# A change to a kernel

A Trainium2 kernel in raw Bass. Each change is traced through the code before it is run; then its result is given, and at the end why.

## The inputs

From the reference program:

~~~python
kernel_name = 'mk_adaln_ffn_d2_seqx_r4_a8d453'
~~~

The reference program's inputs, by name, type and shape:

~~~text
x: float32 [16, 256, 256]
cond_1024: float32 [16, 256]
L0_cond_router_W: float32 [512, 8]
L0_cond_router_bias: float32 [8]
L0_cond_w1: float32 [256, 512]
L0_cond_w3: float32 [256, 512]
L0_cond_w2: float32 [512, 256]
L0_cond_W1e: float32 [8, 256, 256]
L0_cond_W2e: float32 [8, 256, 256]
L0_ffn_gamma: float32 [256]
L0_ffn_beta: float32 [256]
L0_ffn_w_q: float32 [2048, 256]
L0_ffn_keys: float32 [8, 64, 2, 128]
L0_ffn_key_in: float32 [4096, 256]
L0_ffn_key_out: float32 [4096, 256]
L1_cond_Wx: float32 [256, 1024]
L1_cond_Wh: float32 [256, 1024]
L1_cond_b: float32 [1024]
L1_ffn_ln1_g: float32 [256]
L1_ffn_ln1_b: float32 [256]
L1_ffn_w_qkv: float32 [256, 768]
L1_ffn_b_qkv: float32 [768]
L1_ffn_w_o: float32 [256, 256]
L1_ffn_b_o: float32 [256]
L1_ffn_ln2_g: float32 [256]
L1_ffn_ln2_b: float32 [256]
L1_ffn_gate_w: float32 [256, 8]
L1_ffn_gate_b: float32 [8]
L1_ffn_W1: float32 [8, 256, 1024]
L1_ffn_b1: float32 [8, 1024]
L1_ffn_W2: float32 [8, 1024, 256]
L1_ffn_b2: float32 [8, 256]
~~~

## The kernel

This version passes the check below. Parts that the changes do not touch are left out, as marked.

~~~python
import concourse.bass as bass
from concourse import mybir
from contextlib import ExitStack
NB, T, D = 16, 256, 256
N = NB * T
class Program:
    def __init__(self, nc, ctx):
        self.nc, self.ctx = nc, ctx
        self.q = {k: [] for k in ("tensor", "vector", "scalar", "gpsimd", "sync")}
        self.sem = {k: ctx.enter_context(nc.semaphore("s_" + k)) for k in self.q}
        self.count = {k: 0 for k in self.q}
        self.seen = {k: {} for k in self.q}
# ... lines 13 to 15 left out
    def wait(self, eng, after):
        for tok in after:
            if tok is None:
                continue
            sem, v = tok
            if self.seen[eng].get(id(sem), 0) < v:
                self.seen[eng][id(sem)] = v
                self.q[eng].append(lambda e, sem=sem, v=v: e.wait_ge(sem, v))
    def op(self, eng, f, *after, sig=True):
        self.wait(eng, after)
        if not sig:
            self.q[eng].append(f)
            return None
        self.count[eng] += 1
        s = self.sem[eng]
        self.q[eng].append(lambda e: f(e).then_inc(s, 1))
        return (s, self.count[eng])
    def new_sem(self, name):
        s = self.ctx.enter_context(self.nc.semaphore(name))
        self.dma_count[id(s)] = 0
        self.dsems.append(s)
        return s
    def dma(self, eng, out, in_, sem, *after):
        self.wait(eng, after)
        self.dma_count[id(sem)] += 16
        self.q[eng].append(lambda e: e.dma_start(out, in_).then_inc(sem, 16))
        return (sem, self.dma_count[id(sem)])
# ... lines 43 to 52 left out
        self.t, self.words, self.at = t, words, 0
    def take(self, *dims, dt=None):
        n = 1
        for d in dims:
            n *= d
        half = dt is not None and mybir.dt.size(dt) == 2
        w = (n + 1) // 2 if half else n
        w = (w + 7) // 8 * 8
        v = self.t[:, self.at:self.at + w]
        self.at += w
        assert self.at <= self.words, (self.at, self.words)
        if dt is not None:
            v = v.bitcast(dt)
        v = v[:, 0:n]
        if len(dims) == 2:
            v = v.rearrange("p (a b) -> p a b", a=dims[0])
        elif len(dims) == 3:
            v = v.rearrange("p (a b c) -> p a b c", a=dims[0], b=dims[1])
        elif len(dims) == 4:
            v = v.rearrange("p (a b c d) -> p a b c d", a=dims[0], b=dims[1], c=dims[2])
        return v
def build(nc, I, out, dbg=None):
    f32, f16, u32 = mybir.dt.float32, mybir.dt.float16, mybir.dt.uint32
    ALU, ACT, AX = mybir.AluOpType, mybir.ActivationFunctionType, mybir.AxisListType
    WORDS = 53200
    ctx = ExitStack()
    with ctx:
        P = Program(nc, ctx)
        arena = Arena(ctx.enter_context(nc.sbuf_tensor("arena", [128, WORDS], f32)), WORDS)
        ps = ctx.enter_context(nc.psum_tensor("ps", [128, 4096], f32))
        x1d = nc.dram_tensor("x1_scratch", [T, NB, D], f32, kind="Internal").ap()
        x2d = nc.dram_tensor("x2_scratch", [32, 128, D], f32, kind="Internal").ap()
        xsd = nc.dram_tensor("xs_scratch", [9216, D], f32, kind="Internal").ap()
        ysd = nc.dram_tensor("ys_scratch", [9216, D], f32, kind="Internal").ap()
        op, dma = P.op, P.dma
        take = arena.take
        def take_at(at, *dims, dt=None):
            keep, arena.at = arena.at, at
            v = take(*dims, dt=dt)
            arena.at = keep
            return v
        def bank(b, n=1):
            return ps[:, 512 * b:512 * (b + n)]
        free = [()] * 8
        def mm(o, l, r, start, stop, *after, sig=False):
            return op("tensor", lambda e: e.matmul(o, l, r, start=start, stop=stop), *after, sig=sig)
        def tr(o, i, *after, sig=False):
            return op("tensor", lambda e: e.transpose(o, i, ident), *after, sig=sig)
        def act(o, i, fn, *after, bias=0.0, scale=1.0, acc=None):
            if acc is None:
                return op("scalar", lambda e: e.activation(o, i, fn, bias=bias, scale=scale), *after)
            return op("scalar", lambda e: e.activation(o, i, fn, bias=bias, scale=scale, accum_out=acc), *after)
        def tt(o, a, b, alu, *after):
            return op("vector", lambda e: e.tensor_tensor(o, a, b, alu), *after)
        def ts(o, a, s1, s2, o0, o1, *after):
            if o1 is None:
                return op("vector", lambda e: e.tensor_scalar(o, a, s1, None, o0), *after)
            return op("vector", lambda e: e.tensor_scalar(o, a, s1, s2, o0, o1), *after)
        def stt(o, a, s, b, o0, o1, *after):
            return op("vector", lambda e: e.scalar_tensor_tensor(o, a, s, b, o0, o1), *after)
        def cp(o, i, *after):
            return op("vector", lambda e: e.tensor_copy(o, i), *after)
        def red(o, i, alu, *after, neg=False):
            return op("vector", lambda e: e.tensor_reduce(o, i, AX.X, alu, negate=neg), *after)
        def mx8(o, i, *after):
            return op("vector", lambda e: e.max(o, i), *after)
        def ix8(o, m, v, *after):
            return op("vector", lambda e: e.max_index(o, m, v), *after)
        def recip(o, i, *after):
            return op("vector", lambda e: e.reciprocal(o, i), *after)
        def load(tile, name, *after, eng="sync"):
            s = P.new_sem("l_" + name)
            return dma(eng, tile, I[name], s, *after)
        def barrier():
            toks = [(P.sem[k], P.count[k]) for k in P.q if P.count[k]]
            for k in P.q:
                P.wait(k, toks)
        ident = take(128)
        t_id = load(ident, "ident")
        iota8 = take(8)
        t_i8 = load(iota8, "iota8")
# ... lines 134 to 270 stand in the diff
        ba = take(2)
        gb = [load(ga, "gamma"), load(ba, "beta")]
        mv = take(2, 2)
        t = cp(mv, mv0, t)
        a_, b_ = take(2), take(2)
        t = act(a_, mv[:, :, 1], ACT.Sqrt, t, t_eps, bias=epst)
        t = recip(a_, a_, t)
        t = tt(a_, a_, ga, ALU.mult, t, *gb)
        t = tt(b_, mv[:, :, 0], a_, ALU.mult, t)
        t_ab = tt(b_, ba, b_, ALU.subtract, t)
        if dbg:
            s = P.new_sem("dbg0")
            dma("sync", dbg["xcT"], xcT, s)
        if dbg and dbg.get('upto') == 1:
            return finish()
        bf16 = mybir.dt.bfloat16
        Kc = take(2, 1024)
        Wx = take(2, 1024)
        W3 = take(3, 2, 1024, dt=bf16)
        lb = take(8)
        h0 = take(2, 16)
        mark = arena.at
        wq, kT, Wh = take(16, 256), take(16, 64), take(2, 1024)
        wr_ = take(2, 1024)
        t_k = [load(wq, "wq"), load(kT, "keysT")]
        t_wx = [load(Wx, "Wx"), load(Wh, "Wh"), load(lb, "lb"), load(h0, "h0T")]
        for c in range(2):
            for g in range(16):
                b = 2 * c + g // 8
                t = mm(bank(b)[:, 64 * (g % 8):64 * (g % 8) + 64], wq[:, g, 128 * c:128 * c + 128], kT[:, g, :],
                       True, True, *t_k, sig=(g % 8 == 7))
                if g % 8 == 7:
                    t_Kc = cp(Kc[:, c, 512 * (g // 8):512 * (g // 8) + 512], bank(b), t)
        t = ts(Wx[:, :, 768:1024], Wx[:, :, 768:1024], 2.0, None, ALU.mult, None, *t_wx)
        t = ts(lb[:, 6:8], lb[:, 6:8], 2.0, None, ALU.mult, None, t)
        t = ts(Wh[:, :, 0:768], Wh[:, :, 0:768], 0.5, None, ALU.mult, None, t)
        t = cp(W3[:, 0], Wh, t)
        t = tt(wr_, Wh, W3[:, 0], ALU.subtract, t)
        t = cp(W3[:, 1], wr_, t)
        t_W3 = tt(W3[:, 2], wr_, W3[:, 1], ALU.subtract, t)
        t_h0 = ts(h0, h0, 2.0, None, ALU.mult, None, t)
        barrier()
        arena.at = mark
# ... lines 314 to 318 left out
        X = take(128, 64, dt=f16)
# ... lines 320 to 338 left out
        s_xr = [P.new_sem(f"xr{i}") for i in range(2)]
        s_x1 = [P.new_sem(f"x1{i}") for i in range(2)]
        t_c = op("vector", lambda e: e.memset(cst, 0.0))
        barrier()
        free = [()] * 8
        V = {"X_read": None, "G": [None] * 16, "out": [None] * 16, "xW": [None, None], "xW_read": [None, None],
# ... lines 345 to 365 left out
        def topk(blk):
# ... lines 367 to 371 left out
            for g in range(16):
                t2 = ix8(I8[:, g, :], S8[:, g, :], ps[:, 64 * g:64 * g + 64], t1)
# ... lines 374 to 384 left out
            t2 = t1
# ... lines 386 to 395 left out
            io = iota8.unsqueeze(1).to_broadcast([128, 64, 8])
# ... lines 397 to 407 left out
            t2 = red(ss, es, ALU.add, t_es)
            t2 = recip(ss, ss, t2)
            t2 = tt(es, es, ss.unsqueeze(2).to_broadcast([128, 8, 8]), ALU.mult, t2)
            V["Z"] = cp(Z[:, 2], dup(es.rearrange("p a b -> p (a b)")), t2)
        def ztrans():
            for i in range(3):
                t = tr(bank(0)[:, 128 * i:128 * i + 128], Z[:, i].rearrange("p a b -> p (a b)"), V["Z"], *free[0],
                       sig=(i == 2))
# ... lines 416 to 420 left out
            for i in range(4):
                t2 = ts(xh16[:, i], R3[:, 0], -32.0 * i, None, ALU.add, None, t1)
            t2 = cp(xl16, R3[:, 1], t1)
            t2 = cp(wv[:, 0], R3[:, 2], t1)
            V["sp"] = tt(wv[:, 1], R3[:, 2], wv[:, 0], ALU.subtract, t2)
        def xbuild():
            for i in range(4):
                t3 = tt(X[:, 32 * i:32 * i + 32, :], iot, xh16[:, i].unsqueeze(1).to_broadcast([128, 32, 64]),
                        ALU.is_equal, V["sp"], t_iot, V["X_read"])
                yield 1
            t3 = tt(Y12[:, 1], iot, xl16.unsqueeze(1).to_broadcast([128, 32, 64]), ALU.is_equal, V["sp"])
            yield 1
            for i in range(2):
                t3 = tt(Y12[:, i], Y12[:, 1], wv[:, i].unsqueeze(1).to_broadcast([128, 32, 64]), ALU.mult, t3)
# ... lines 435 to 449 left out
        def outmm(jp):
            for j in (2 * jp, 2 * jp + 1):
                t = mm(bank(7)[:, 0:256], G[:, j, :], kout[:, j, :], j == 0, j == 31, V["A"], t_kout, *free[7],
                       sig=(j % 2 == 1))
# ... lines 454 to 482 left out
        def split_h(src, n, after):
# ... lines 484 to 486 left out
            t2 = cp(h3[:, n, :, 1], hr, t)
# ... lines 488 to 581 left out
        for t_ in range(8 * NBLK - 16, 8 * NBLK - 8):
# ... lines 583 to 587 left out
        for t_ in range(8 * NBLK - 8, 8 * NBLK):
# ... lines 589 to 591 left out
        if dbg:
            dma("sync", dbg["hT"], xcT, P.new_sem("dbg1"))
        if dbg and dbg.get('upto') == 3:
            return finish()
        arena.at = after_a
        hall = take(32, 256)
# ... lines 598 to 605 left out
        t_g = [load(gw, "gate_w"), load(gb_, "gate_b")]
        lgt = take(32, 8)
        stt6, mv1, rstd = take(32, 6), take(32, 2), take(32)
        free = [()] * 8
        hT = xcT.rearrange("p c (t b) -> p c t b", b=16)
        for m in range(32):
            q, thf = m // 2, m % 2
            b = m % 4
            for c in range(2):
                t = tr(bank(b)[:, 128 * c:128 * c + 128], hT[:, c, 128 * thf:128 * thf + 128, q], *free[b],
                       sig=(c == 1))
# ... lines 617 to 623 left out
        arena_m = arena.at
# ... lines 625 to 629 left out
        NP = 4
# ... lines 631 to 635 left out
        on, oT = take(2, 256), take(2, 256)
# ... lines 637 to 639 left out
        s_i = [P.new_sem(f"xi{i}") for i in range(NXB)]
        s_o = [P.new_sem(f"xo{i}") for i in range(NXB)]
        t_xo = [None] * NXB
        free = [()] * 8
        R = {k: None for k in ("xh", "h1T", "kT", "on", "oT", "h2")}
# ... lines 645 to 687 left out
        def post(sq):
# ... lines 689 to 711 left out
            t_x = []
# ... lines 713 to 715 left out
            for j in range(2):
# ... lines 717 to 721 left out
                t2 = op("vector", lambda e, m=m: e.bn_stats(stt6[:, m], hall[:, m]), t1)
                t3 = tt(xb[x], xb[x], hall[:, m], ALU.add, t1, t_x[j])
# ... lines 724 to 729 left out
            for m in (2 * sq, 2 * sq + 1):
                t2 = ts(hall[:, m], hall[:, m], mv1[:, m, 0:1], rstd[:, m:m + 1], ALU.subtract, ALU.mult, t1)
# ... lines 732 to 752 left out
        t_e, t_pt, t_tr, t_pv = {}, {}, {}, {}
        def scores(n):
# ... lines 755 to 762 left out
            for hh in range(2):
                t2 = act(Pp[n % NP][:, hh], bank(b)[:, 256 * hh:256 * hh + 256], ACT.Exp, t1, t_tr.get(n - NP),
# ... lines 765 to 770 left out
        def transposes(n):
            b = 4 + n % 2
            for a in range(4):
                t = tr(bank(b)[:, 128 * a:128 * a + 128], Pp[n % NP][:, a // 2, 128 * (a % 2):128 * (a % 2) + 128], t_e[n],
                       *free[b], sig=(a == 3))
            t_tr[n] = t
            t_pt[n] = cp(PT[n % NP], bank(b).rearrange("p (a b) -> p a b", a=4), t, t_pv.get(n - NP))
            free[b] = (t_pt[n],)
        def values(n):
            sq, qb, p_ = n // 16, n // 8 % 2, n % 8
            i = sq % 2
            for a in range(4):
                h, kb = 2 * p_ + a // 2, a % 2
                t = mm(bank(6 + i)[:, 256 * qb + 16 * h:256 * qb + 16 * h + 16], PT[n % NP][:, a],
                       vv[i][:, kb, 16 * h:16 * h + 16], kb == 0, kb == 1, t_pt[n], Q["v"][i], *free[6 + i], sig=(a == 3))
# ... lines 786 to 788 left out
        for _ in pre(0):
# ... lines 790 to 792 left out
        for n in range(NU + 3):
            if n < NU:
                if n % 16 == 0:
                    for _ in gp:
                        pass
                    gp = pre(n // 16 + 1) if n // 16 < 15 else iter(())
                scores(n)
            if 2 <= n < NU + 2:
                transposes(n - 2)
            if n >= 3:
                values(n - 3)
                if (n - 3) % 16 == 15:
                    for _ in gq:
                        pass
                    gq = post((n - 3) // 16)
            next(gp, None)
            next(gq, None)
        for _ in gq:
            pass
        t_lg = Q["lg"]
        t_x2 = list(t_xo)
        for k in P.q:
            P.wait(k, t_x2)
# ... lines 816 to 822 stand in the diff
            t_w1 = dma("sync", Wr1[:, e], I["W1"][:, e].rearrange("p a b -> p (a b)"), s_w[0])
# ... lines 824 to 834 stand in the diff
        o1, o2, oo = take(32, 8), take(32, 8), take(32, 8)
        dd = take(32)
        cum, tot, pre_ = take(32, 8), take(32, 8), take(32, 8)
        cnt8, cntu, nb8, end8 = take(8), take(8, dt=u32), take(8), take(8)
        cmp_ = take(72, 8)
        sf = take(2, 32)
        eidf = take(72)
        assert arena.at <= after_a
        free = [()] * 8
        t = t_lg
        for m in range(32):
            t1 = mx8(mm8[:, m], lgt[:, m], t)
        for m in range(32):
            t2 = ix8(ii8[:, m], mm8[:, m], lgt[:, m], t1)
        t = cp(ii8f, ii8, t2)
# ... lines 850 to 897 stand in the diff
        arena.at = base
        Wb1, Wb2 = [take(2, 1024) for _ in range(2)], [take(8, 256) for _ in range(2)]
        assert arena.at <= after_a
        arena.at = after_a
        NX = 4
        xs = [take(256) for _ in range(NX)]
        hb = [take(2, 128) for _ in range(2)]
        hid = [take(8, 128) for _ in range(2)]
        yb = [take(256) for _ in range(NX)]
        bb1 = [take(8) for _ in range(2)]
        b2r = take(8, 256)
        assert arena.at <= after_a + 8192
        t_b2 = load(b2r, "b2")
        s_xs = [P.new_sem(f"xs{i}") for i in range(NX)]
        s_y = [P.new_sem(f"y{i}") for i in range(NX)]
        free = [()] * 8
        E = {"xs": {}, "xsr": [None] * NX, "w1": {}, "w2": {}, "w1r": [None, None], "w2r": [None, None], "br": [(), ()],
             "hb": {}, "hbr": [None, None], "hid": {}, "hidr": [None, None], "y": [None] * NX}
        def xs_load(n):
            E["xs"][n] = dma("sync", xs[n % NX], xsd[128 * n:128 * n + 128, :], s_xs[n % NX], E["xsr"][n % NX], t_sc)
        reg = {}
        def copy1(n):
            i = n % 2
            def first(e):
                reg[n] = e.value_load(eid[0:1, n:n + 1], min_val=0, max_val=7)
                return e.tensor_copy(Wb1[i].rearrange("p a b -> p (a b)").unsqueeze(1), Wr1[:, bass.ds(reg[n], 1)])
            op("vector", first, t_w1, t_eid, E["w1r"][i], *E["br"][i])
            E["w1"][n] = op("vector", lambda e: e.tensor_copy(bb1[i].unsqueeze(1), b1[:, bass.ds(reg[n], 1)]))
        def copy2(n):
            i = n % 2
            def second(e):
                r = e.value_load(eid[0:1, n:n + 1], min_val=0, max_val=7)
                return e.activation(Wb2[i].rearrange("p a b -> p (a b)").unsqueeze(1), Wr2[:, bass.ds(r, 1)], ACT.Copy)
            E["w2"][n] = op("scalar", second, t_w2, t_eid, E["w2r"][i])
        def head(n):
            i = n % 2
            for c in range(2):
                t = tr(bank(i)[:, 128 * c:128 * c + 128], xs[n % NX][:, 128 * c:128 * c + 128], E["xs"][n], *free[i],
                       sig=(c == 1))
            E["xsr"][n % NX] = t
            for c in range(2):
                E["hb"][n] = act(hb[i][:, c], bank(i)[:, 128 * c:128 * c + 128], ACT.Identity, t, E["hbr"][i],
                                 bias=lnp[:, 3, c:c + 1], scale=lnp[:, 2, c:c + 1])
            free[i] = (E["hb"][n],)
        def up(n):
            i = n % 2
            for f in range(8):
                b = 2 + 2 * i + f // 4
                o = bank(b)[:, 128 * (f % 4):128 * (f % 4) + 128]
                for k in range(2):
                    t = mm(o, Wb1[i][:, k, 128 * f:128 * f + 128], hb[i][:, k], k == 0, k == 1, E["w1"][n], E["hb"][n],
                           *free[b], sig=(k == 1))
                if f == 3:
                    for g in range(4):
                        t1 = ts(hid[i][:, g], bank(b)[:, 128 * g:128 * g + 128], bb1[i][:, g:g + 1], 0.0, ALU.add, ALU.max,
                                t, E["hidr"][i])
                    free[b] = (t1,)
                if f == 7:
                    for g in range(4):
                        t2 = act(hid[i][:, 4 + g], bank(b)[:, 128 * g:128 * g + 128], ACT.Relu, t, E["hidr"][i], E["w1"][n],
                                 bias=bb1[i][:, 4 + g:5 + g])
                    free[b] = (t2,)
            E["w1r"][i] = E["hbr"][i] = t
            E["br"][i] = (t1, t2)
            E["hid"][n] = (t1, t2)
        def down(n):
            i = n % 2
            o = bank(6 + i)[:, 0:256]
            for f in range(8):
                t = mm(o, hid[i][:, f], Wb2[i][:, f], f == 0, f == 7, *E["hid"][n], E["w2"][n], *free[6 + i], sig=(f == 7))
            E["w2r"][i] = E["hidr"][i] = t
            t = op("vector", lambda e: e.tensor_tensor(yb[n % NX].unsqueeze(1), o.unsqueeze(1), b2r[:, bass.ds(reg[n], 1)],
                                                       ALU.add), t, t_b2, E["y"][n % NX])
            free[6 + i] = (t,)
            E["y"][n % NX] = dma("sync", ysd[128 * n:128 * n + 128, :], yb[n % NX], s_y[n % NX], t)
        for n in range(3):
            xs_load(n)
        copy1(0)
        head(0)
        for n in range(NBK + 1):
            if n < NBK:
                if n + 1 < NBK:
                    head(n + 1)
                    copy1(n + 1)
                copy2(n)
                up(n)
            if n:
                down(n - 1)
# ... lines 986 to 1013 stand in the diff
    def kp(a, k):
        return np.ascontiguousarray(a.reshape(k, 128, *a.shape[1:]).swapaxes(0, 1))
    def rep(a):
        return np.ascontiguousarray(np.broadcast_to(a.reshape(1, -1), (128, a.size)))
    x = i["x"]
    cond = i["cond_1024"]
    cT = kp(np.ascontiguousarray(cond.T), 2)
    d = {
        "xT": kp(np.ascontiguousarray(x.transpose(2, 1, 0)).reshape(256, N), 2),
        "xtb": np.ascontiguousarray(x.transpose(1, 0, 2)).reshape(32, 128, 256),
        "condT": np.ascontiguousarray(np.tile(cT, (1, 1, 8))),
        "h0T": cT,
        "rW": kp(i["L0_cond_router_W"], 4),
        "rb": rep(i["L0_cond_router_bias"]),
        "w1": kp(i["L0_cond_w1"], 2), "w3": kp(i["L0_cond_w3"], 2), "w2": kp(i["L0_cond_w2"], 4),
        "W1e": np.ascontiguousarray(i["L0_cond_W1e"].reshape(8, 2, 128, 256).transpose(2, 0, 1, 3)),
        "W2e": np.ascontiguousarray(i["L0_cond_W2e"].reshape(8, 2, 128, 256).transpose(2, 0, 1, 3)),
        "gamma": np.ascontiguousarray(i["L0_ffn_gamma"].reshape(2, 128).T),
        "beta": np.ascontiguousarray(i["L0_ffn_beta"].reshape(2, 128).T),
        "wq": kp(i["L0_ffn_w_q"], 16),
# ... lines 1034 to 1046 left out
        "b1": np.ascontiguousarray(i["L1_ffn_b1"].reshape(8, 8, 128).transpose(2, 0, 1)),
# ... lines 1048 to 1050 left out
        "tri": np.triu(np.ones((128, 128), np.float32), 1),
        "iota72": np.tile(np.arange(72, dtype=np.float32), (128, 1)),
        "iota8": np.tile(np.arange(8, dtype=np.float32), (128, 1)),
# ... lines 1054 to 1071 left out
~~~

## The check

Each version is built for the chip and then run in the instruction-level simulator with its race detector on. The run must end, and the outputs must be finite and agree with the reference within bounds. A version can fail by a data race, a semaphore race, a deadlock, NaN or inf, wrong values, a read of memory that it has not written, or a refusal by the build. The simulator fills memory that was never written with NaN and refuses most reads of bytes that still belong to an earlier tile.

## Change 1, to the kernel above

~~~diff
--- before.py
+++ after.py
@@ -134,137 +134,256 @@
         epst = take(1)
         t_eps = op("vector", lambda e: e.memset(epst, 1e-5))
         base = arena.at
-        zt = take_at(WORDS - 2304, 2304)
-        t_z = op("gpsimd", lambda e: e.memset(zt, 0.0))
-        s_z = P.new_sem("zero")
-        for i in range(8):
-            t_zero = dma("scalar", xsd.rearrange("(p n) d -> p (n d)", p=128)[:, 2304 * i:2304 * i + 2304], zt, s_z, t_z)
         def finish():
             P.wait("sync", [(v, P.dma_count[id(v)]) for v in P.dsems])
             P.emit(ctx.enter_context(nc.Block()))
+        NBK = 72
+        tri, ones, i72 = take(128), take(128), take(72)
+        slot, g12, eid = take(2, 32, dt=u32), take(2, 32), take(72, dt=u32)
+        base = arena.at
         xcT = take(2, N)
         after_a = arena.at
-        xT = [take(2, 512) for _ in range(2)]
-        s_xT = [P.new_sem(f"xT{i}") for i in range(2)]
+        xT, xtok, sh = take(2, N), take(32, 256), take(32, 256)
+        zt = take_at(after_a + 16384, 2304)
+        t_z = op("gpsimd", lambda e: e.memset(zt, 0.0))
+        w1, w3, w2 = take(2, 512), take(2, 512), take(4, 256)
+        we_at = arena.at
+        W1e, W2e = take(8, 512), take(8, 512)
+        silu_s, hs = take(512), take(4, 512)
+        scratch = arena.at
+        arena.at = base
         cT, rW, rb = take(2, 128), take(4, 8), take(8)
+        TL = take(8)
+        sg, sl, m8, i8f = take(32, 8), take(32, 8), take(32, 8), take(32, 8)
+        i8 = take(32, 8, dt=u32)
+        o1, o2, oo = take(32, 8), take(32, 8), take(32, 8)
+        cum, tot, pre_ = take(32, 8), take(32, 8), take(32, 8)
+        cnt8, cntu, nb8, end8 = take(8), take(8, dt=u32), take(8), take(8)
+        cmp_ = take(72, 8)
+        sf, eidf = take(2, 32), take(72)
+        dn, fl, rr = take(32), take(32), take(32)
+        assert arena.at <= after_a
+        arena.at = scratch
         t_r = [load(cT, "condT"), load(rW, "rW"), load(rb, "rb")]
-        w1, w3, w2 = take(2, 512), take(2, 512), take(4, 256)
-        t_xT = {}
-        def load_x(s, *after):
-            t_xT[s] = dma("sync", xT[s % 2], I["xT"][:, :, 512 * s:512 * (s + 1)], s_xT[s % 2], *after)
-        load_x(0)
+        s_xT = [P.new_sem(f"xT{i}") for i in range(8)]
+        t_xT = [dma("sync", xT[:, :, 512 * i:512 * i + 512], I["xT"][:, :, 512 * i:512 * i + 512], s_xT[i])
+                for i in range(8)]
         t_w = [load(w1, "w1"), load(w3, "w3"), load(w2, "w2")]
-        W1e, W2e = take(8, 2, 256), take(8, 2, 256)
-        t_e = [load(W1e, "W1e"), load(W2e, "W2e")]
-        load_x(1)
-        TL = take(8)
-        comb = take(4, 8)
-        sg, sl, m8, oh = take(4, 8), take(4, 8), take(4, 8), take(2, 4, 8)
-        i8 = take(4, 8, dt=u32)
-        i8f, sel, dn, fl, rr = take(4, 8), take(2, 4, 8), take(4), take(4), take(4)
-        sv = take(2, 4)
-        silu_s, hs = take(512), take(4, 512)
-        he = [take(2, 512) for _ in range(2)]
-        acc = take(4, 256)
-        st = take(2, 8, 6)
-        for k in range(2):
-            t = mm(bank(0)[:, 0:8], cT[:, k, :], rW[:, 2 + k, :], k == 0, k == 1, *t_r, sig=(k == 1))
-        t_TL = cp(TL, bank(0)[:, 0:8], t)
-        free[0] = (t_TL,)
-        t_acc_read = None
-        t_he = [(), ()]
-        t_hs_read = None
-        t_bn = None
-        for s in range(8):
-            x_ = xT[s % 2]
-            for j in range(4):
+        t_tri = [load(tri, "tri"), load(i72, "iota72")]
+        s_z = P.new_sem("zero")
+        for i in range(8):
+            t_zero = dma("sync", xsd.rearrange("(p n) d -> p (n d)", p=128)[:, 2304 * i:2304 * i + 2304], zt, s_z, t_z)
+        t_tok = dma("sync", xtok, I["xtb"].rearrange("m p d -> p m d"), P.new_sem("xtok"))
+        t_e = [dma("sync", w.rearrange("p e (a b) -> p e a b", a=2), I[n_], P.new_sem(n_))
+               for n_, w in (("W1e", W1e), ("W2e", W2e))]
+        t_one = op("vector", lambda e: e.memset(ones, 1.0))
+        def assign(o1, o2, oo, cum, tot, pre_, cnt8, cntu, nb8, end8, cmp_, sf, eidf, t):
+            t_oo = tt(oo, o1, o2, ALU.add, t)
+            oof = oo.rearrange("p a b -> p (a b)")
+            t = mm(bank(6)[:, 0:256], tri, oof, True, True, t_oo, *t_tri, *free[6], sig=True)
+            t3 = mm(bank(7)[:, 0:256], ones, oof, True, True, t_oo, t_one, *free[7], sig=True)
+            t_cum = cp(cum, bank(6)[:, 0:256].rearrange("p (a b) -> p a b", b=8), t)
+            t_tot = cp(tot, bank(7)[:, 0:256].rearrange("p (a b) -> p a b", b=8), t3)
+            free[6], free[7] = (t_cum,), (t_tot,)
+            for e in range(8):
+                t = op("vector", lambda v, e=e: v.tensor_tensor_scan(pre_[:, :, e], ones[:, 0:32], tot[:, :, e], 0.0,
+                                                                     ALU.mult, ALU.add), t_tot, t_one)
+            t = ts(cnt8, pre_[:, 31, :], 127.0, None, ALU.add, None, t)
+            t = cp(cntu, cnt8, t)
+            t = ts(cntu, cntu, 7, None, ALU.logical_shift_right, None, t)
+            t = cp(nb8, cntu, t)
+            t_end = op("vector", lambda v: v.tensor_tensor_scan(end8, ones[:, 0:8], nb8, 0.0, ALU.mult, ALU.add), t)
+            t = tt(nb8, end8, nb8, ALU.subtract, t_end)
+            t = ts(nb8, nb8, 128.0, None, ALU.mult, None, t)
+            t = tt(pre_, pre_, tot, ALU.subtract, t)
+            t = tt(cum, cum, pre_, ALU.add, t)
+            t = tt(cum, cum, nb8.unsqueeze(1).to_broadcast([128, 32, 8]), ALU.add, t)
+            for i, o_ in enumerate((o1, o2)):
+                t2 = tt(pre_, cum, o_, ALU.mult, t)
+                t = red(sf[:, i], pre_, ALU.add, t2)
+            t_slot = cp(slot, sf, t)
+            t = tt(cmp_, end8.unsqueeze(1).to_broadcast([128, 72, 8]), i72.unsqueeze(2).to_broadcast([128, 72, 8]),
+                   ALU.is_le, t_slot)
+            t = red(eidf, cmp_, ALU.add, t)
+            t = ts(eidf, eidf, 7.0, None, ALU.min, None, t)
+            return t_slot, cp(eid, eidf, t)
+        def scatter(name, src, *after):
+            s_sc = P.new_sem(name)
+            P.wait("gpsimd", after)
+            for m in range(32):
                 for k in range(2):
-                    t = mm(bank(0)[:, 8 * j:8 * j + 8], x_[:, k, 128 * j:128 * j + 128], rW[:, k, :], k == 0, k == 1,
-                           t_xT[s], *free[0], sig=(j == 3 and k == 1))
-            lg = bank(0)[:, 0:32].rearrange("p (a b) -> p a b", a=4)
-            t = tt(sl, lg, TL.unsqueeze(1).to_broadcast([128, 4, 8]), ALU.add, t, t_TL)
-            free[0] = (t,)
-            t_s = act(sg, sl, ACT.Sigmoid, t)
-            t = tt(sl, sg, rb.unsqueeze(1).to_broadcast([128, 4, 8]), ALU.add, t_s)
-            for j in range(4):
-                t1 = mx8(m8[:, j, :], sl[:, j, :], t)
-            for j in range(4):
-                t1 = ix8(i8[:, j, :], m8[:, j, :], sl[:, j, :], t1)
-            t = cp(i8f, i8, t1)
-            io = iota8.unsqueeze(1).to_broadcast([128, 4, 8])
+                    P.dma_count[id(s_sc)] += 16
+                    P.q["gpsimd"].append(lambda e, m=m, k=k: e.indirect_dma_start(
+                        xsd, bass.IndirectOffsetOnAxis(ap=slot[:, k, m:m + 1], axis=0), src[:, m], None)
+                        .then_inc(s_sc, 16))
+            return (s_sc, P.dma_count[id(s_sc)])
+        def gather(dst, m, sem, *after):
+            P.wait("gpsimd", after)
             for k in range(2):
-                t1 = tt(oh[:, k], i8f[:, :, k:k + 1].to_broadcast([128, 4, 8]), io, ALU.is_equal, t, t_i8)
-                t1 = tt(sel[:, k], oh[:, k], sg, ALU.mult, t1)
-                t1 = red(sv[:, k], sel[:, k], ALU.add, t1)
-            t = tt(dn, sv[:, 0], sv[:, 1], ALU.add, t1)
-            t = ts(fl, dn, 1e-9, None, ALU.is_gt, None, t)
-            t = ts(rr, dn, 1e-9, None, ALU.add, None, t)
-            t = recip(rr, rr, t)
-            t = tt(rr, rr, fl, ALU.mult, t)
-            t = ts(fl, fl, -0.5, 0.5, ALU.mult, ALU.add, t)
-            rrb = rr.unsqueeze(2).to_broadcast([128, 4, 8])
-            flb = fl.unsqueeze(2).to_broadcast([128, 4, 8])
-            t = tt(sel[:, 0], sel[:, 0], sel[:, 1], ALU.add, t)
-            t = tt(sel[:, 0], sel[:, 0], rrb, ALU.mult, t)
-            t = tt(oh[:, 0], oh[:, 0], oh[:, 1], ALU.add, t)
-            t = tt(oh[:, 0], oh[:, 0], flb, ALU.mult, t)
-            t_comb = tt(comb, oh[:, 0], sel[:, 0], ALU.add, t)
+                P.dma_count[id(sem)] += 16
+                P.q["gpsimd"].append(lambda e, k=k: e.indirect_dma_start(
+                    dst[:, k], None, ysd, bass.IndirectOffsetOnAxis(ap=slot[:, k, m:m + 1], axis=0)).then_inc(sem, 16))
+            return (sem, P.dma_count[id(sem)])
+        F = {"hs": None, "w2": None}
+        t_sh = {}
+        def shared(s):
+            x_ = xT[:, :, 512 * s:512 * s + 512]
             for c in range(4):
-                for w, b in ((w1, 2), (w3, 3)):
+                u = 2 * (c % 2)
+                for w, b in ((w1, u), (w3, u + 1)):
                     for k in range(2):
                         t = mm(bank(b), w[:, k, 128 * c:128 * c + 128], x_[:, k, :], k == 0, k == 1, t_xT[s],
                                *t_w, *free[b], sig=(k == 1))
-                    if b == 2:
+                    if b == u:
                         t_u = t
-                t_si = act(silu_s, bank(2), ACT.Silu, t_u, t_hs_read)
-                t_hs = tt(hs[:, c, :], silu_s, bank(3), ALU.mult, t_si, t)
-                t_hs_read = t_hs
-                free[2], free[3] = (t_si,), (t_hs,)
+                t_si = act(silu_s, bank(u), ACT.Silu, t_u, F["hs"])
+                F["hs"] = t_hs = tt(hs[:, c, :], silu_s, bank(u + 1), ALU.mult, t_si, t, F["w2"])
+                free[u], free[u + 1] = (t_si,), (t_hs,)
             for j in range(4):
+                b = 4 + j // 2
                 for c in range(4):
-                    t = mm(bank(4 + j // 2)[:, 256 * (j % 2):256 * (j % 2) + 256], hs[:, c, 128 * j:128 * j + 128],
-                           w2[:, c, :], c == 0, c == 3, t_hs, *free[4 + j // 2], sig=(c == 3))
+                    t = mm(bank(b)[:, 256 * (j % 2):256 * (j % 2) + 256], hs[:, c, 128 * j:128 * j + 128],
+                           w2[:, c, :], c == 0, c == 3, t_hs, *free[b], sig=(c == 3))
                 if j % 2:
-                    b = 4 + j // 2
-                    t_acc = act(acc[:, j - 1:j + 1, :], bank(b).rearrange("p (a b) -> p a b", a=2), ACT.Copy, t,
-                                t_acc_read)
-                    free[b] = (t_acc,)
-            for e in range(8):
-                h_ = he[e % 2]
-                for c in range(2):
-                    b = 2 + c
-                    for k in range(2):
-                        t = mm(bank(b), W1e[:, e, k, 128 * c:128 * c + 128], x_[:, k, :], k == 0, k == 1, t_e[0],
-                               *free[b], sig=(k == 1))
-                    t_h = act(h_[:, c, :], bank(b), ACT.Gelu, t, *t_he[e % 2])
-                    free[b] = (t_h,)
+                    t_sh[s] = act(sh[:, 4 * s + j - 1:4 * s + j + 1, :], bank(b).rearrange("p (a b) -> p a b", a=2),
+                                  ACT.Copy, t, t_zero)
+                    free[b] = (t_sh[s],)
+            F["w2"] = t
+        shared(0)
+        for k in range(2):
+            t = mm(bank(7)[:, 0:8], cT[:, k, :], rW[:, 2 + k, :], k == 0, k == 1, *t_r, sig=(k == 1))
+        t_TL = cp(TL, bank(7)[:, 0:8], t)
+        free[7] = (t_TL,)
+        for m in range(32):
+            for k in range(2):
+                t = mm(bank(6)[:, 8 * m:8 * m + 8], xT[:, k, 128 * m:128 * m + 128], rW[:, k, :], k == 0, k == 1,
+                       t_xT[m // 4], sig=(m == 31 and k == 1))
+        lg = bank(6)[:, 0:256].rearrange("p (a b) -> p a b", a=32)
+        t = tt(sl, lg, TL.unsqueeze(1).to_broadcast([128, 32, 8]), ALU.add, t, t_TL)
+        free[6] = (t,)
+        t_s = act(sg, sl, ACT.Sigmoid, t)
+        shared(1)
+        t = tt(sl, sg, rb.unsqueeze(1).to_broadcast([128, 32, 8]), ALU.add, t_s)
+        for j in range(32):
+            t1 = mx8(m8[:, j, :], sl[:, j, :], t)
+        for j in range(32):
+            t1 = ix8(i8[:, j, :], m8[:, j, :], sl[:, j, :], t1)
+        t = cp(i8f, i8, t1)
+        io = iota8.unsqueeze(1).to_broadcast([128, 32, 8])
+        for k, o_ in enumerate((o1, o2)):
+            t1 = tt(o_, i8f[:, :, k:k + 1].to_broadcast([128, 32, 8]), io, ALU.is_equal, t, t_i8)
+            t1 = tt(oo, o_, sg, ALU.mult, t1)
+            t1 = red(g12[:, k], oo, ALU.add, t1)
+        t_sv = t1
+        t_slot, t_eid = assign(o1, o2, oo, cum, tot, pre_, cnt8, cntu, nb8, end8, cmp_, sf, eidf, t_sv)
+        t = tt(dn, g12[:, 0], g12[:, 1], ALU.add, t_eid)
+        t = ts(fl, dn, 1e-9, None, ALU.is_gt, None, t)
+        t = ts(rr, dn, 1e-9, None, ALU.add, None, t)
+        t = recip(rr, rr, t)
+        t = tt(rr, rr, fl, ALU.mult, t)
+        t = ts(fl, fl, -0.5, 0.5, ALU.mult, ALU.add, t)
+        t = tt(g12, g12, rr.unsqueeze(1).to_broadcast([128, 2, 32]), ALU.mult, t)
+        t_g12 = tt(g12, g12, fl.unsqueeze(1).to_broadcast([128, 2, 32]), ALU.add, t)
+        t_sc = scatter("scatter0", xtok, t_slot, t_zero, t_tok)
+        for s in range(2, 5):
+            shared(s)
+        NX = 4
+        Wa1, Wa2 = [take(2, 256) for _ in range(2)], [take(2, 256) for _ in range(2)]
+        xs = [take(256) for _ in range(NX)]
+        hb, hid = [take(2, 128) for _ in range(2)], [take(2, 128) for _ in range(2)]
+        yb = [take(256) for _ in range(NX)]
+        s_xs = [P.new_sem(f"axs{i}") for i in range(NX)]
+        s_y = [P.new_sem(f"ay{i}") for i in range(NX)]
+        A = {"xs": {}, "xsr": [None] * NX, "w1": {}, "w2": {}, "w1r": [None, None], "w2r": [None, None],
+             "hb": {}, "hbr": [None, None], "hid": {}, "hidr": [None, None], "y": [None] * NX}
+        def a_load(n):
+            A["xs"][n] = dma("sync", xs[n % NX], xsd[128 * n:128 * n + 128, :], s_xs[n % NX], A["xsr"][n % NX], t_sc)
+        def a_head(n):
+            i = n % 2
+            for c in range(2):
+                t = tr(bank(i)[:, 128 * c:128 * c + 128], xs[n % NX][:, 128 * c:128 * c + 128], A["xs"][n], t_id,
+                       *free[i], sig=(c == 1))
+            A["xsr"][n % NX] = t
+            A["hb"][n] = act(hb[i], bank(i)[:, 0:256].rearrange("p (a b) -> p a b", a=2), ACT.Copy, t, A["hbr"][i])
+            free[i] = (A["hb"][n],)
+        a_reg = {}
+        def a_copy1(n):
+            i = n % 2
+            def first(e):
+                a_reg[n] = e.value_load(eid[0:1, n:n + 1], min_val=0, max_val=7)
+                return e.tensor_copy(Wa1[i].rearrange("p a b -> p (a b)").unsqueeze(1), W1e[:, bass.ds(a_reg[n], 1)])
+            A["w1"][n] = op("vector", first, t_eid, *t_e, A["w1r"][i])
+        def a_copy2(n):
+            i = n % 2
+            A["w2"][n] = op("vector", lambda e: e.tensor_copy(Wa2[i].rearrange("p a b -> p (a b)").unsqueeze(1),
+                                                              W2e[:, bass.ds(a_reg[n], 1)]), A["w2r"][i])
+        def a_up(n):
+            i = n % 2
+            for c in range(2):
+                for k in range(2):
+                    t = mm(bank(2 + i)[:, 128 * c:128 * c + 128], Wa1[i][:, k, 128 * c:128 * c + 128], hb[i][:, k],
+                           k == 0, k == 1, A["w1"][n], A["hb"][n], *free[2 + i], sig=(c == 1 and k == 1))
+            A["w1r"][i] = A["hbr"][i] = t
+            A["hid"][n] = t = act(hid[i], bank(2 + i)[:, 0:256].rearrange("p (a b) -> p a b", a=2), ACT.Gelu, t,
+                                  A["hidr"][i])
+            free[2 + i] = (t,)
+        def a_down(n):
+            i = n % 2
+            for c in range(2):
+                t = mm(bank(4 + i)[:, 0:256], hid[i][:, c], Wa2[i][:, c], c == 0, c == 1, A["hid"][n], A["w2"][n], *free[4 + i],
+                       sig=(c == 1))
+            A["w2r"][i] = A["hidr"][i] = t
+            t = cp(yb[n % NX], bank(4 + i)[:, 0:256], t, A["y"][n % NX])
+            free[4 + i] = (t,)
+            A["y"][n % NX] = dma("sync", ysd[128 * n:128 * n + 128, :], yb[n % NX], s_y[n % NX], t)
+        for n in range(3):
+            a_load(n)
+        a_copy1(0)
+        a_copy2(0)
+        a_head(0)
+        for n in range(NBK + 1):
+            if n + 1 < NBK:
+                a_head(n + 1)
+                a_copy1(n + 1)
+            if n < NBK:
+                a_up(n)
+            if n:
+                a_down(n - 1)
+            if n + 1 < NBK:
+                a_copy2(n + 1)
+            if n + 3 < NBK:
+                a_load(n + 3)
+        t_ys = list(A["y"])
+        arena.at = after_a + 8192
+        ya = [take(2, 256) for _ in range(16)]
+        assert arena.at == after_a + 16384
+        arena.at = we_at
+        ya += [take(2, 256) for _ in range(16)]
+        assert arena.at == we_at + 8192
+        arena.at = WORDS - 256
+        st = take(2, 8, 6)
+        s_g = [P.new_sem(f"ag{i}") for i in range(8)]
+        t_y = {}
+        for m in range(32):
+            t_y[m // 4] = gather(ya[m], m, s_g[m // 4], *t_ys)
+        for s in range(5, 8):
+            shared(s)
+        for s in range(8):
+            for m in range(4 * s, 4 * s + 4):
+                t = stt(sh[:, m], ya[m][:, 0], g12[:, 0, m:m + 1], sh[:, m], ALU.mult, ALU.add, t_sh[s], t_y[s], t_g12)
+                t = stt(sh[:, m], ya[m][:, 1], g12[:, 1, m:m + 1], sh[:, m], ALU.mult, ALU.add, t)
+            for c in range(2):
+                b = 6 + c
                 for j in range(4):
-                    b = 4 + j
-                    o = bank(b)[:, 0:256]
-                    for c in range(2):
-                        t = mm(o, h_[:, c, 128 * j:128 * j + 128], W2e[:, e, c, :], c == 0, c == 1, t_h, t_e[1],
-                               *free[b], sig=(c == 1))
-                    t_a = stt(acc[:, j, :], o, comb[:, j, e:e + 1], acc[:, j, :], ALU.mult, ALU.add, t, t_acc, t_comb)
-                    free[b] = (t_a,)
-                t_acc = t_a
-                t_he[e % 2] = (t,)
-            if s + 2 < 8:
-                load_x(s + 2, t_he[0][0], t_he[1][0])
-            for c in range(2):
-                b = c
-                for j in range(4):
-                    t = tr(bank(b)[:, 128 * j:128 * j + 128], acc[:, j, 128 * c:128 * c + 128], t_acc, t_id, *free[b],
-                           sig=(j == 3))
+                    t1 = tr(bank(b)[:, 128 * j:128 * j + 128], sh[:, 4 * s + j, 128 * c:128 * c + 128], t, *free[b],
+                            sig=(j == 3))
                 o = xcT[:, c, 512 * s:512 * s + 512]
-                t_x = act(o, bank(b), ACT.Copy, t, scale=1.0 / 3.0)
+                t_x = act(o, bank(b), ACT.Copy, t1, scale=1.0 / 3.0)
                 free[b] = (t_x,)
                 t_bn = op("vector", lambda e, c=c, s=s, o=o: e.bn_stats(st[:, c, s, :], o), t_x)
-            t_acc_read = t
         mv0 = take(2, 2)
         for c in range(2):
             t = op("vector", lambda e, c=c: e.bn_aggr(mv0[:, c, :], st[:, c].rearrange("p a b -> p (a b)")), t_bn)
-        for k in P.q:
-            P.wait(k, [t_zero])
         barrier()
         arena.at = after_a
         ga = take(2)
@@ -816,7 +935,6 @@
         barrier()
         if dbg and dbg.get('upto') == 4:
             return finish()
-        NBK = 72
         Wr1, Wr2 = take_at(arena_m, 8, 2048), take_at(arena_m + 16384, 8, 2048)
         s_w = [P.new_sem(f"ew{i}") for i in range(2)]
         for e in range(8):
@@ -824,11 +942,7 @@
             t_w2 = dma("sync", Wr2[:, e], I["W2"][:, e].rearrange("p a b -> p (a b)"), s_w[1])
         arena.at = qkv_at
         b1 = take(8, 8)
-        tri, ones = take(128), take(128)
-        i72 = take(72)
-        t_g = [load(b1, "b1", eng="scalar"), load(tri, "tri", eng="scalar"), load(i72, "iota72", eng="scalar")]
-        t_one = op("vector", lambda e: e.memset(ones, 1.0))
-        slot, g12, eid = take(2, 32, dt=u32), take(2, 32), take(72, dt=u32)
+        t_g = [load(b1, "b1", eng="scalar")]
         assert arena.at <= qkv_at + 2048
         arena.at = base
         mm8, ii8, ii8f = take(32, 8), take(32, 8, dt=u32), take(32, 8)
@@ -850,48 +964,14 @@
         io = iota8.unsqueeze(1).to_broadcast([128, 32, 8])
         t2 = tt(o1, ii8f[:, :, 0:1].to_broadcast([128, 32, 8]), io, ALU.is_equal, t)
         t2 = tt(o2, ii8f[:, :, 1:2].to_broadcast([128, 32, 8]), io, ALU.is_equal, t)
-        t_oo = tt(oo, o1, o2, ALU.add, t2)
-        oof = oo.rearrange("p a b -> p (a b)")
-        t = mm(bank(3)[:, 0:256], tri, oof, True, True, t_oo, *t_g, sig=True)
-        t3 = mm(bank(4)[:, 0:256], ones, oof, True, True, t_oo, t_one, sig=True)
         g1, g2 = g12[:, 0], g12[:, 1]
-        t1 = tt(dd, mm8[:, :, 1], mm8[:, :, 0], ALU.subtract, t_oo)
+        t1 = tt(dd, mm8[:, :, 1], mm8[:, :, 0], ALU.subtract, t2)
         t1 = act(g2, dd, ACT.Exp, t1)
-        t_cum = cp(cum, bank(3)[:, 0:256].rearrange("p (a b) -> p a b", b=8), t)
-        t_tot = cp(tot, bank(4)[:, 0:256].rearrange("p (a b) -> p a b", b=8), t3)
-        for e in range(8):
-            t = op("vector", lambda v, e=e: v.tensor_tensor_scan(pre_[:, :, e], ones[:, 0:32], tot[:, :, e], 0.0, ALU.mult,
-                                                                 ALU.add), t_tot, t_one)
-        t = ts(cnt8, pre_[:, 31, :], 127.0, None, ALU.add, None, t)
-        t = cp(cntu, cnt8, t)
-        t = ts(cntu, cntu, 7, None, ALU.logical_shift_right, None, t)
-        t = cp(nb8, cntu, t)
-        t_end = op("vector", lambda v: v.tensor_tensor_scan(end8, ones[:, 0:8], nb8, 0.0, ALU.mult, ALU.add), t)
-        t = tt(nb8, end8, nb8, ALU.subtract, t_end)
-        t = ts(nb8, nb8, 128.0, None, ALU.mult, None, t)
-        t = tt(pre_, pre_, tot, ALU.subtract, t)
-        t = tt(cum, cum, pre_, ALU.add, t)
-        t = tt(cum, cum, nb8.unsqueeze(1).to_broadcast([128, 32, 8]), ALU.add, t)
-        for i, o_ in enumerate((o1, o2)):
-            t2 = tt(pre_, cum, o_, ALU.mult, t)
-            t = red(sf[:, i], pre_, ALU.add, t2)
-        t_slot = cp(slot, sf, t)
-        t = tt(cmp_, end8.unsqueeze(1).to_broadcast([128, 72, 8]), i72.unsqueeze(2).to_broadcast([128, 72, 8]), ALU.is_le,
-               t_slot)
-        t = red(eidf, cmp_, ALU.add, t)
-        t = ts(eidf, eidf, 7.0, None, ALU.min, None, t)
-        t_eid = cp(eid, eidf, t)
+        t_slot, t_eid = assign(o1, o2, oo, cum, tot, pre_, cnt8, cntu, nb8, end8, cmp_, sf, eidf, t2)
+        t_sc = scatter("scatter1", hall, t_slot)
         t1 = ts(g1, g2, 1.0, None, ALU.add, None, t1)
         t1 = recip(g1, g1, t1)
-        t1 = tt(g2, g2, g1, ALU.mult, t1)
-        s_sc = P.new_sem("scatter")
-        P.wait("gpsimd", (t_slot, t_zero))
-        for m in range(32):
-            for k in range(2):
-                P.dma_count[id(s_sc)] += 16
-                P.q["gpsimd"].append(lambda e, m=m, k=k: e.indirect_dma_start(
-                    xsd, bass.IndirectOffsetOnAxis(ap=slot[:, k, m:m + 1], axis=0), hall[:, m], None).then_inc(s_sc, 16))
-        t_sc = (s_sc, P.dma_count[id(s_sc)])
+        t_g12 = tt(g2, g2, g1, ALU.mult, t1)
         for k in P.q:
             P.wait(k, [t_sc])
         barrier()
@@ -986,28 +1066,24 @@
             if n + 3 < NBK:
                 xs_load(n + 3)
         t_ys = list(E["y"])
-        arena.at = base
-        NG = 8
-        ya = [take(2, 256) for _ in range(NG)]
-        xo = [take(256) for _ in range(NG)]
-        s_g = [P.new_sem(f"g{i}") for i in range(NG)]
-        s_x2 = [P.new_sem(f"x2{i}") for i in range(NG)]
-        s_out = [P.new_sem(f"out{i}") for i in range(NG)]
-        t_gr, t_out = [None] * NG, [None] * NG
-        for m in range(32):
-            q, thf = m // 2, m % 2
-            i = m % NG
-            for k in range(2):
-                P.wait("gpsimd", (t_gr[i], *t_ys))
-                P.dma_count[id(s_g[i])] += 16
-                P.q["gpsimd"].append(lambda e, m=m, k=k, i=i: e.indirect_dma_start(
-                    ya[i][:, k], None, ysd, bass.IndirectOffsetOnAxis(ap=slot[:, k, m:m + 1], axis=0)).then_inc(s_g[i], 16))
-            t_y = (s_g[i], P.dma_count[id(s_g[i])])
-            t = dma("sync", xo[i], x2d[m], s_x2[i], t_out[i], *t_x2)
-            t = stt(xo[i], ya[i][:, 0], g12[:, 0, m:m + 1], xo[i], ALU.mult, ALU.add, t, t_y)
-            t = stt(xo[i], ya[i][:, 1], g12[:, 1, m:m + 1], xo[i], ALU.mult, ALU.add, t)
-            t_gr[i] = t
-            t_out[i] = dma("sync", out[q, 128 * thf:128 * thf + 128, :], xo[i], s_out[i], t)
+        arena.at = arena_m
+        ya = [take(2, 256) for _ in range(32)]
+        xo = [take(256) for _ in range(32)]
+        s_g = [P.new_sem(f"g{i}") for i in range(8)]
+        s_x2 = [P.new_sem(f"x2{i}") for i in range(8)]
+        s_out = P.new_sem("out")
+        t_x2 = {}
+        for g in range(8):
+            t_x2[g] = dma("sync", arena.t[:, arena_m + 16384 + 1024 * g:arena_m + 17408 + 1024 * g]
+                          .rearrange("p (a b) -> p a b", a=4), x2d[4 * g:4 * g + 4].rearrange("m p d -> p m d"), s_x2[g],
+                          E["w2"][NBK - 1])
+        for g in range(8):
+            for m in range(4 * g, 4 * g + 4):
+                t_y = gather(ya[m], m, s_g[g], *t_ys)
+            for m in range(4 * g, 4 * g + 4):
+                t = stt(xo[m], ya[m][:, 0], g12[:, 0, m:m + 1], xo[m], ALU.mult, ALU.add, t_x2[g], t_y, t_g12)
+                t = stt(xo[m], ya[m][:, 1], g12[:, 1, m:m + 1], xo[m], ALU.mult, ALU.add, t)
+                dma("sync", out[m // 2, 128 * (m % 2):128 * (m % 2) + 128, :], xo[m], s_out, t)
         finish()
 def layout(i):
     import numpy as np
~~~

### Trace

1. The diff, hunk by hunk.
- Hunk 1, head: `zt` moves to `after_a + 16384`. `tri, ones, i72, slot, g12, eid` become persistent below a new `base`. `xT, xtok, sh`, `w1, w3, w2`, `W1e, W2e`, `silu_s, hs` are taken, and the routing tiles are laid over `xcT`.
- Hunk 1, helpers: `assign` (banks 6, 7), `scatter`, `gather`, `shared` (banks 0 to 5).
- Hunk 1, body: routing for all 32 tiles, `scatter0` into `xsd`, a 72-block expert loop (banks 0 to 5, sems `axs`, `ay`), a gather into `ya` (sems `ag`), a combine, and transposes in banks 6, 7. The waits on `t_zero` before the barrier go.
- Hunk 2: `NBK = 72` moves up.
- Hunk 3: `tri`, `ones`, `i72`, `slot` and others leave the `qkv_at` area. `t_g` shrinks to the load of `b1`.
- Hunk 4: the inline slot code becomes `assign(...)` and `scatter("scatter1", ...)`.
- Hunk 5: the final gather uses 32 `ya`, 32 `xo`, grouped `x2d` loads and one `out` semaphore.

2. Space in the first phase, in words. `ident` 128, `iota8` 8 and `epst` 8 give 144. `tri` 128, `ones` 128, `i72` 72, `slot` 64, `g12` 64, `eid` 72 add 528, so `base` = 672. `after_a` = 8864. `xT` ends at 17056, `xtok` at 25248, `sh` at 33440, `w1, w3, w2` at 36512 (`we_at`), `W1e, W2e` at 44704, `hs` at 47264. `Wa1, Wa2` reach 49312, `xs` 50336, `hb, hid` 51360, `yb` 52384. `st` is at 52944 to 53040 and `mv0` ends at 53048, below 53200 by 152 words (608 bytes). It fits. The routing tiles sum to 3960, below 8192.

3. Does `zt` (25248 to 27552) collide with `sh`? The first writer of `sh` is the Copy in `shared`, which waits `t, t_zero`. `t_zero` is value 128, all eight zero DMAs. Closed.

4. Are `xcT` writes ordered after the routing reads in the same bytes? The Copy into `o` waits `t1`, the transposes wait the `stt` result, and that waits `t_g12`, whose chain runs after `t_eid`. The tensor read of `cT` precedes `t_TL`. Ordered.

5. `shared` by hand. With c = 0 and 2, u = 0; with c = 1 and 3, u = 2. Each `mm` waits `free[b]`. `silu_s` waits `F["hs"]`, and `hs` waits `F["w2"]`, the last down matmul of the previous call. Banks 4, 5 are released by `t_sh[s]`. No bank has two open groups.

6. Routing math. Before, comb = sel·rr + oh·fl; now g = sv·rr + fl per choice, which is the same weight. Token order of `xtb` (x transposed 1,0,2) is t·16+b, as in `xT`. `W1e` arrives as [128, 8, 2, 256] and the destination is split with `a=2`, so shapes match. 8192 rows over 128 plus 8 gives 72 blocks at most.

7. The `oo` reuse for k = 1: `tt(oo, o_, sg, ...)` waits the new `o2` token, a later vector count than the `red` for k = 0. In `assign`, `i72` is awaited by the tensor queue through `*t_tri`, and `t_cum` follows that matmul. Both hold.

8. The expert loop. n = 0: `a_head(1)`, `a_copy1(1)`, `a_up(0)`, `a_copy2(1)`, `a_load(3)`. n = 36: `a_copy1(37)` waits `w1r[1]` from `a_up(35)`. `a_down(35)` runs on banks 5 with `w2` of 35, then `a_copy2(37)` waits `w2r[1]` from that same down. `a_load(39)` uses slot 3, whose `xsr` is from head 35. n = 72: only `a_down(71)`. Each wait names an earlier issue, so no cycle appears. `a_reg[n]` is set on vector before `a_copy2(n)` reads it. Whether 144 vector register loads fit is something the Trainium skill does not say.

9. Gathers into `ya`: tiles 0 to 15 lie over `xtok`, 16 to 31 over `W1e, W2e`. `*t_ys` comes after the last vector copies, and `a_load` waited `t_sc`, so the old reads are over. `t_y[m // 4]` ends as 128, the total of each `ag` semaphore, which suits the Trainium skill's page on DMA: only the full count means that all data landed.

10. The dropped `t_zero` waits: `scatter0` waits `t_zero`, and every later use of `xsd` follows `t_sc`. Phase two leaves finite old rows in the padding, and those results are never gathered.

11. Hunks 3 and 4: which waits left with the removed block? The old line was `mm(bank(3)[:, 0:256], tri, oof, True, True, t_oo, *t_g, sig=True)`, and `t_g` held `b1`, `tri` and `iota72`. It was the place where the `b1` load was awaited. Now `t_g = [load(b1, "b1", eng="scalar")]`, and `assign` waits `*t_tri` instead. Who else waits `t_g`? The printed code from there to the end of the kernel is complete. `mx8`, `ix8`, `cp(ii8f...)`, `tt(o1...)`, `tt(dd...)`, `assign`, `scatter1` and the `ts/recip/tt` on `g1, g2` do not name it. `P.wait(k, [t_sc])` is another semaphore.

12. Does the barrier cover it? `barrier` collects `P.sem[k], P.count[k]` for the engines only; `dma` raises `dma_count`, not `count`. The semaphore `l_b1` is not in it.

13. The reader: `copy1(n)` puts `first` on vector with waits `t_w1, t_eid, E["w1r"][i], *E["br"][i]`, then `e.tensor_copy(bb1[i].unsqueeze(1), b1[:, bass.ds(reg[n], 1)])` with none. `t_w1` is on `ew0`, issued from sync; `b1` is issued from scalar on its own semaphore. The same DMA page says that DMAs are not ordered by queue or engine, only by the completion semaphore. The DMA write of `b1` and the vector read for n = 0 are therefore unordered. The only wait on `l_b1` is in `finish`, after the reads.

14. Remaining places. Wb1 and Wb2 total 8192, exactly up to `after_a`. In hunk 5, `ya` takes 16384 words and `xo` begins at `arena_m + 16384`, matching the grouped loads. Those wait `E["w2"][NBK - 1]`, the last read of `Wr2`, and the sync queue waited the old `t_x2` earlier. `out` is awaited only at its total. Nothing else is found. The later phases' totals, grown by 528 words, stand in left-out lines.

15. Weighing: the routing and expert rewrite traces clean. The lost wait on the `b1` load is present on every schedule, as no chain leads from `l_b1` to the vector read. The load would usually land long before, so values would be right, but the race detector should report the unordered DMA write and read. The forecast is a data race on `b1`. The lesser risk is a space refusal in unseen lines.

Verdict before the run: it fails with a data race (chance of passing: 5 in 100).

### Result

The version failed with a data race.

~~~text
RaceCondition: Single-core race (core 0)
READ(arena) without proper synchronization with prior op WRITE(arena) that updates l_b1 to 16, but this READ only waited on l_b1 >= 0. The prior op is SDMA packets on HWDGE queue of Activation (qActDynamicHW) engines 0,1,2,3,4,5,6,7,8,9,10,11,12,13,14,15 (#0 on engine 0).
Prior Instruction I-53198 : ACT DMACopy wait:S[s_gpsimd]>=257 out=[dt.float32@arena_set+17064:[[53200, 128], [1, 64]]] in=[dt.float32@in_b1_set:[[64, 128], [1, 64]]] queue=qActDynamicHW mode=Copy oob_is_err=True cce_op=AluOpType.bypass single_packet=False ant_dge_precooked=True  update:S[l_b1]+=16
Current Instruction I-45944 : DVE TensorCopy out=[dt.float32@arena_set+13472:[[53200, 128], [1, 8]]] in=[dt.float32@arena_set:R[DVE_tmp_45951][[53200, 128], [1, 8]]]  update:S[s_vector]++1
~~~

## Trying a fix

Step 13 found this: the DVE TensorCopy at I-45944, writing `bb1[0]` at 13472, waited only for `l_b1 >= 0`, while the ACT DMACopy at I-53198 fills `b1` at 17064 and raises `l_b1` to 16. The vector reader must name `t_g`.

~~~diff
--- before.py
+++ after.py
@@ -1003,5 +1003,5 @@
                 return e.tensor_copy(Wb1[i].rearrange("p a b -> p (a b)").unsqueeze(1), Wr1[:, bass.ds(reg[n], 1)])
             op("vector", first, t_w1, t_eid, E["w1r"][i], *E["br"][i])
-            E["w1"][n] = op("vector", lambda e: e.tensor_copy(bb1[i].unsqueeze(1), b1[:, bass.ds(reg[n], 1)]))
+            E["w1"][n] = op("vector", lambda e: e.tensor_copy(bb1[i].unsqueeze(1), b1[:, bass.ds(reg[n], 1)]), *t_g)
         def copy2(n):
             i = n % 2
~~~

`t_g` holds the token for `l_b1` at 16, so the first bias copy waits for the whole load and later copies follow it on vector. The load waits on no expert block, so no cycle arises; no space or semaphore is added. The risk is a fault hidden behind this race, in the later expert blocks or the final grouped gather. Their printed waits trace as ordered, so a pass is likely. Chance of passing: 90 in 100.

The patched version passed the check.

The run confirms that the wait closes the race and that no hidden fault stops the rest of the kernel; the patched version was not run on a chip. The patch cures the fault: `*t_g` puts the missing order on the reader itself. A wait for `t_g` earlier on the vector queue would serve as well. `seen` drops the repeats, so only the first bias copy gets a wait. No part of the change is given up, and the printed code shows no other place to mend.

## Why change 1 failed

The Trainium skill's page on DMA decides it: only the full completion count shows that the data landed. Before the change, the matmul carrying `*t_g` supplied that wait: `t_cum` waited for the matmul, and later vector work and `barrier()` followed.

A chip is exposed too, since nothing orders the read; old bytes in place of the biases are possible, though the early issue of the load makes them unlikely (inferred, not run).

The trace in hindsight. The forecast was right, and steps 11 to 13 decided it. Recounted: `base` 672, `after_a` 8864, 47264, 52384, 53048, routing 3960, gather total 128, 144 register loads. The doubts in steps 8 and 14, register loads and space in left-out lines, are settled: the failing version was built and ran as far as the race, and the patched version ran to the end. The space doubt rested on unseen lines.

To carry over. When a change drops or replaces a wait, follow every load that it covered to its readers and find a wait that still covers it. A barrier built from engine counts does not by itself cover a DMA; it does where one of the counted instructions follows a wait for that DMA's semaphore.
